# A change to a kernel

A Trainium2 kernel in raw Bass. Each change is traced through the code before it is run; then its result is given, and at the end why.

## The inputs

From the reference program:

~~~python
kernel_name = 'mk_audio_tower_d2_tok_audfeat512_r4_f5960c'
~~~

The reference program's inputs, by name, type and shape:

~~~text
x: float32 [16, 375, 128]
L0_tok_Wl: float32 [124, 128]
L0_tok_bl: float32 [124]
L0_tok_bias: float32 [128]
L0_tok_Wc: float32 [512, 128, 31]
L0_tok_bc: float32 [512]
L0_tok_W2: float32 [128, 512]
L0_tok_b2: float32 [128]
L0_attn_gamma: float32 [128]
L0_attn_beta: float32 [128]
L0_attn_w_qkv: float32 [1536, 128]
L0_attn_b_qkv: float32 [1536]
L0_attn_w_pos: float32 [512, 128]
L0_attn_w_out: float32 [128, 512]
L0_attn_b_out: float32 [128]
L0_attn_u_bias: float32 [8, 64]
L0_attn_v_bias: float32 [8, 64]
L0_ffn_gate_w: float32 [8, 128]
L0_ffn_w1: float32 [8, 256, 128]
L0_ffn_w2: float32 [8, 128, 256]
L0_ffn_sg_gate: float32 [256, 128]
L0_ffn_sg_up: float32 [256, 128]
L0_ffn_sg_down: float32 [128, 256]
L1_attn_w_in: float32 [384, 128]
L1_attn_b_in: float32 [384]
L1_attn_w_out: float32 [128, 128]
L1_attn_b_out: float32 [128]
L1_ffn_gate_w: float32 [64, 128]
L1_ffn_gate_b: float32 [64]
L1_ffn_w1: float32 [64, 128, 64]
L1_ffn_w3: float32 [64, 128, 64]
L1_ffn_w2: float32 [64, 64, 128]
~~~

## The kernel

This version passes the check below. Parts that the changes do not touch are left out, as marked.

~~~python
from contextlib import ExitStack
import numpy as np
import concourse.bass as bass
from concourse import mybir
F32 = mybir.dt.float32
F16 = mybir.dt.float16
BF16 = mybir.dt.bfloat16
U32 = mybir.dt.uint32
ALU = mybir.AluOpType
ACT = mybir.ActivationFunctionType
AX = mybir.AxisListType
B, T, C = 16, 375, 128
TAPS = 31
TOK = T - TAPS + 1
J = 3
A = TOK // J
# ... lines 17 to 20 left out
TW = TT + TAPS - 1
TP = TILES * TT
BROW = TW * HEADS_T
HID = 512
OC = HID // 128
H0, DH = 8, 64
E0, F0 = 8, 256
E1, F1, CAP = 64, 64, 256
# ... lines 29 to 34 stand in the diff
ALPHA = 1.6732632423543772848170429916717
LAMBDA = 1.0507009873554804934193349852946
EPS = 1e-5
UNITS = H0 * J
NE = 8
FILLS = 8
NHID = 2 * (E0 + 1)
PAIRS = H0 // 2
# ... lines 43 to 50 left out
PRODUCTS = [(0, (0, 1, 2, 3)), (2, (0, 2)), (1, (0, 1)), (4, (2, 3)), (3, (1, 3)),
            (5, (0,)), (6, (2,)), (7, (1,)), (8, (3,))]
GROUPS = [(0, 1), (2, 3), (4,), (5, 6), (7, 8)]
NPROD = len(PRODUCTS)
# ... lines 55 to 80 left out
def unit(u):
# ... lines 82 to 189 left out
    for use, _ in uses:
# ... lines 191 to 193 left out
BANKS = 5
# ... lines 195 to 198 left out
C_USES = [("group", o, n) for o in range(OC) for n in range(len(GROUPS))] + [("w2", r) for r in range(2)]
# ... lines 200 to 221 left out
def pair_of(x):
    return x // 2 if isinstance(x, int) else Index(x.reg, x.off // 2, 1)
def parity(x):
    return (x if isinstance(x, int) else x.off) % 2
# ... lines 226 to 228 left out
        at = lambda n: back(b, -n) if have(n) else None
        self.b, self.parity = b, parity(b)
# ... lines 231 to 234 left out
        self.before = "first" if isinstance(b, int) and b == 1 else "full"
# ... lines 236 to 238 left out
def build(nc, dram, out, per):
    ctx = ExitStack()
    totals, named = {}, {}
    def sb(name, shape, dt=F32):
        return ctx.enter_context(nc.sbuf_tensor(name, shape, dt))
    class Signal:
        def __init__(self, name, each=1, by=1, primed=0):
            self.h, self.name, self.by, self.primed = ctx.enter_context(nc.semaphore(name)), name, by, primed
            self.each = each if each else per.get(name, 1)
            named[name] = self
        def at(self, b, k):
            return times(b, self.each * self.by) + (k + self.primed) * self.by
    with ctx:
        ident = sb("ident", [128, 128])
# ... lines 253 to 289 left out
        tokens = sb("tokens", [A, J])
# ... lines 291 to 351 left out
        area_h = sb("area_h", [128, 8 * TOK + 2 * TOK + NP * TOK])
# ... lines 353 to 375 left out
        gsum = sb("gsum", [A, J])
# ... lines 377 to 383 left out
        rows = [sb(f"rows{i}", [A, J, ROW]) for i in range(2)]
        sc = sb("sc", [A, J, E1])
# ... lines 386 to 391 left out
        mr = sb("mr", [A, J, E1])
        sel = sb("sel", [A, J, E1], BF16)
        carry = sb("carry", [A, E1])
        pos = sb("pos", [A, J, E1])
        slot_i = [sb(f"slot_i{i}", [A, J * 8], U32) for i in range(2)]
        W = [ctx.enter_context(nc.psum_tensor(f"W{i}", [128, 512], F32)) for i in range(BANKS)]
        L = ctx.enter_context(nc.psum_tensor("L", [128, 512], F32))
        Cb = [ctx.enter_context(nc.psum_tensor(f"Cb{i}", [128, 512], F32)) for i in range(2)]
        s_first = ctx.enter_context(nc.semaphore("logit_weights_loaded"))
        s_tokw = ctx.enter_context(nc.semaphore("tok_weights_loaded"))
        s_curw = ctx.enter_context(nc.semaphore("layer_weights_loaded"))
        s_stage = [ctx.enter_context(nc.semaphore(f"conv_stage_loaded{i}")) for i in range(3)]
        s_pad = ctx.enter_context(nc.semaphore("pads_zeroed"))
        s_zero = ctx.enter_context(nc.semaphore("band_zeroed"))
        s_held = ctx.enter_context(nc.semaphore("pool_held"))
        s_bandz = ctx.enter_context(nc.semaphore("band_dram_zeroed"))
        s_sum = ctx.enter_context(nc.semaphore("filter_sums_ready"))
        s_hi = ctx.enter_context(nc.semaphore("conv_hi_ready"))
        s_lo = ctx.enter_context(nc.semaphore("conv_lo_ready"))
        s_store = [ctx.enter_context(nc.semaphore(f"filters_stored{i}")) for i in range(SETUP_RING)]
        s_ident = ctx.enter_context(nc.semaphore("half_identity_ready"))
        s_set = ctx.enter_context(nc.semaphore("setup_dve_step"))
        s_pos = ctx.enter_context(nc.semaphore("setup_pos_ready"))
        s_posu = ctx.enter_context(nc.semaphore("setup_pos_used"))
        s_bias = ctx.enter_context(nc.semaphore("score_biases_ready"))
        s_off = ctx.enter_context(nc.semaphore("score_offsets_ready"))
        s_setup = ctx.enter_context(nc.semaphore("setup_done"))
        s_split = ctx.enter_context(nc.semaphore("split_weights_loaded"))
        s_whi = ctx.enter_context(nc.semaphore("layer_hi_ready"))
        s_vb = ctx.enter_context(nc.semaphore("value_bias_projected"))
        s_fill = ctx.enter_context(nc.semaphore("slots_emptied"))
# ... lines 423 to 438 left out
        xh_ready = [Signal("xh_ready"), Signal("late_xh_ready", 2), Signal("mix_xh_ready")]
# ... lines 440 to 462 left out
        y_added = Signal("y_added", E0 + 1)
# ... lines 464 to 472 left out
        step_main = Signal("dve_step_main", None)
        step_mix = Signal("dve_step_mix", None)
        step_late = Signal("dve_step_late", None)
        step_tok = Signal("dve_step_tok", None)
        rows_sent = [Signal(f"rows_sent{i}", J * 8, 16, primed=1 - i) for i in range(2)]
# ... lines 478 to 489 left out
        step_conv = Signal("dve_step_conv", None)
        step_seq = Signal("dve_step_phases", None)
# ... lines 492 to 502 left out
        def wait_freed(eng, ro, use):
# ... lines 504 to 516 left out
            sig = named[name]
            eng.wait_ge(sig.h, sig.at(back(ro.b, ago + behind), k))
# ... lines 519 to 531 left out
        filters_d = nc.dram_tensor("filters_dram", (CHUNKS, C, 2 * KT * 128), F16, kind="Internal").ap()
        band_skew = [bass.AP(tensor=band_d.tensor, offset=r * TILES * TT * BROW,
                             ap=[[BROW + HEADS_T, TT], [TT * BROW, TILES], [1, LK]]) for r in range(2)]
        band_rows = [band_d[r].rearrange("i t n -> t i n") for r in range(2)]
        first_loads = [(wlT, dram["wlT"]), (tok_bl, dram["tok_bl"].partition_broadcast(TT)),
                       (tok_mask, dram["tok_mask"])]
        tok_loads = [(ident, dram["ident"]), (tok_bias, dram["tok_bias"]), (conv_b, dram["conv_b"]),
                     (w2T, dram["w2T"]), (b2, dram["b2"].partition_broadcast(A))]
        layer_loads = [(beta, dram["beta"]),
                       (q_b, dram["q_b"]), (k_b, dram["k_b"]), (v_b, dram["v_b"]), (peT, dram["peT"]), (wposT, dram["wposT"]), (woT, dram["woT"]), (bo, dram["bo"].partition_broadcast(A)),
                       (gate0T, dram["gate0T"]), (w2eT, dram["w2eT"]),
                       (sdT, dram["sdT"]), (winT, dram["winT"]),
                       (bin_row, dram["bin_row"].partition_broadcast(A)),
                       (bo1, dram["bo1"].partition_broadcast(A)),
                       (gate1_b, dram["gate1_b"].partition_broadcast(A)), (tri_f, dram["tri"])]
        prime_loads = [(slot_base, dram["slot_base"]), (uv, dram["uv"]), (tokens, dram["tokens"]),
                       (gamma, dram["gamma"]), (kvmask, dram["kvmask"]), (wo1T, dram["wo1T"]),
                       (gate1T, dram["gate1T"]), (bin_col, dram["bin_col"])]
        def ap(x):
            return x if isinstance(x, bass.AP) else x.ap()
        areas = [area_k[:, :], qv[:, :], area_h[:, :]]
        used = [0] * 3
        def carve(area, n):
            used[area] += n
            assert used[area] <= areas[area].shape[1]
            return areas[area][:, used[area] - n:used[area]]
        e_rows = [carve(0, 2 * ROW).rearrange("p (c n) -> p c n", c=2) for _ in range(NE)]
        e_w13 = [carve(0, 2 * F1) for _ in range(NE)]
        e_w2 = [carve(0, C)[0:F1, :] for _ in range(NE)]
        e_y = [carve(1, 2 * C).rearrange("p (c n) -> p c n", c=2) for _ in range(NE)]
        e_idx = [carve(1, 2).bitcast(U32) for _ in range(NE)]
        e_xT = [carve(1, CAP) for _ in range(2)]
# ... lines 564 to 570 stand in the diff
        t_th = Signal("t_tanh", NE)
        t_s = Signal("t_step", None)
        t_h = Signal("t_h_ready", NE)
        t_yps = Signal("t_y_full", NE)
        t_y = Signal("t_y_ready", NE)
        t_out = [Signal(f"t_added{i}", 2, 16, primed=1) for i in range(NE)]
        t_sum = ctx.enter_context(nc.semaphore("sums_joined"))
        sum_rows = -(-(NTOK + CAP) // CAP) * CAP
        odd_d = nc.dram_tensor("odd_sum_dram", (sum_rows, C), F32, kind="Internal").ap()
        sums = [out, odd_d]
        up_bank = W[3:] + Cb
# ... lines 582 to 585 left out
        def filter_of(i, half):
            o, (_, phase) = i // NPROD, PRODUCTS[i % NPROD]
            if len(phase) == 4:
                return f_p
            if phase in ((0, 2), (1, 3)):
                return f_ab[:, :, phase[0] * 128:(phase[0] + 1) * 128]
            if len(phase) == 2:
                return f_cd[:, :, phase[0] * 64:phase[0] * 64 + 128]
            return phases[STAGE_OF[o]][:, :, phase[0], :]
# ... lines 595 to 597 left out
        def wait_filter(eng, i):
            o, phase = i // NPROD, PRODUCTS[i % NPROD][1]
            if len(phase) == 1:
                wait_raw(eng, o)
            else:
                eng.wait_ge(s_sum, 3 * o + (3 if phase in ((0, 1), (2, 3)) else 2))
# ... lines 604 to 608 left out
        def _(sp):
            def load_turned(tb):
                if not (isinstance(tb, int) and tb == 0):
                    sp.wait_ge(lg_full.h, lg_full.at(back(tb, 1), 1))
                src = bass.AP(tensor=xTp.tensor, offset=times(tb, C * TP), ap=[[TP, C], [1, TP]])
                sp.dma_start(x_T[:, :], src).then_inc(xT_loaded.h, 16)
            def load_windows(tb):
                if not (isinstance(tb, int) and tb == 0):
                    sp.wait_ge(tok_full.h, tok_full.at(back(tb, 1), len(TOK_USE)))
                src = bass.AP(tensor=xpad.tensor, offset=times(tb, (TP + 30) * C),
                              ap=[[C, TW], [TT * C, TILES], [1, C]])
                sp.dma_start(x_win[:, :, :], src).then_inc(xw_loaded.h, 16)
            def write_bands(tb):
                sp.wait_ge(taps_ready.h, taps_ready.at(tb, 1))
                sp.dma_start(band_skew[parity(tb)], lg[:, :, :]).then_inc(band_out.h, 16)
            def read_band(tb, t):
                if t == 0:
                    sp.wait_ge(band_out.h, band_out.at(tb, 1))
                if t >= 2:
                    sp.wait_ge(tok_full.h, tok_full.at(tb, 1 + TOK_USE.index(f"bT{t - 2}")))
                sp.dma_start(band[:, t % 2, :], band_rows[parity(tb)][:, t, :]).then_inc(band_in[t % 2].h, 16)
            load_turned(0)
            for dst, src in first_loads:
                sp.dma_start(ap(dst) if not isinstance(dst, bass.AP) else dst, src).then_inc(s_first, 16)
            sp.wait_ge(s_zero, 1)
            for rows_d in band_rows:
                for t in range(0, TILES, 2):
                    sp.dma_start(rows_d[:, t:t + 2, :], band[:, :, :]).then_inc(s_bandz, 16)
            load_windows(0)
            load_turned(1)
            for dst, src in tok_loads:
                sp.dma_start(ap(dst) if not isinstance(dst, bass.AP) else dst, src).then_inc(s_tokw, 16)
            load_turned(2)
            sp.wait_ge(s_bandz, 64)
# ... lines 643 to 664 left out
            every_batch(sp, iteration)
            def load_rows(pr, i):
                sp.dma_start(e_rows[i], slots_e[pr * NE + i]).then_inc(t_load[i].h, 16)
            def load_weights(pr, i):
                e = pr * NE + i
                sp.dma_start(e_w13[i][:, 0:F1], dram["w1e"][e]).then_inc(t_load[i].h, 16)
                sp.dma_start(e_w13[i][:, F1:], dram["w3e"][e]).then_inc(t_load[i].h, 16)
                sp.dma_start(e_w2[i], dram["w2e"][e]).then_inc(t_load[i].h, 16)
            slots_e = slots_d.rearrange("(e c p) n -> e p c n", c=2, p=128)
# ... lines 674 to 681 stand in the diff
                for i in range(NE):
                    sp.wait_ge(t_y.h, t_y.at(pr - 1, i + 1))
                    load_rows(pr, i)
                    load_weights(pr, i)
        @block.gpsimd
        def _(pool):
            pool.memset(minus_half[:, :], -0.5)
# ... lines 689 to 691 left out
            def load_raw(o):
                pool.dma_start(stage[STAGE_OF[o]][:, 0:TAPS * 128], dram["wc"][o]).then_inc(s_stage[STAGE_OF[o]], 16)
            pool.wait_ge(s_bandz, 64)
            load_raw(0)
            for sig, (dst, src) in zip(t_out, prime_loads):
                pool.dma_start(ap(dst), src).then_inc(sig.h, 16)
            pool.dma_start(out[NTOK:, :], dram["empty_slots"][:, 0:C]).then_inc(h3_stored.h, 16)
# ... lines 699 to 706 left out
            for name in "wqT", "wkT", "wvT", "w1T", "sgT", "suT":
                n = dram[name].shape[1]
                pool.dma_start(w_stage[:, at:at + n], dram[name]).then_inc(s_split, 16)
                at += n
            def empty_slots(n):
                first = n * (E1 // FILLS)
                ins = pool.dma_start(slots_d.rearrange("(e s) n -> e (s n)", e=E1)[first:first + E1 // FILLS, :],
                                     dram["empty_slots"].rearrange("s n -> (s n)").unsqueeze(0)
# ... lines 715 to 717 left out
                else:
                    ins.then_inc(rows_sent[0].h, 16)
# ... lines 720 to 733 left out
            def add_expert(f, e):
                pool.wait_ge(y_scaled.h, y_scaled.at(f, e + 1))
                pool.tensor_tensor(h1[:, :], h1[:, :], xh[2][:, :, :].rearrange("p j c -> p (j c)"), ALU.add)\
                    .then_inc(y_added.h, 1)
            def scatter(b, first, n):
                pool.wait_ge(rows_ready.h, rows_ready.at(b, 1))
                hold()
                for m in range(first, first + n):
                    pool.indirect_dma_start(
                        out=slots_d, out_offset=bass.IndirectOffsetOnAxis(ap=slot_i[parity(b)][:, m:m + 1], axis=0),
                        in_=rows[parity(b)][:, m // 8, :], in_offset=None, bounds_check=SLOTS - 1, oob_is_err=False)\
                        .then_inc(rows_sent[parity(b)].h, 16)
            SENDS = J * 8
            def iteration(ro):
# ... lines 748 to 759 left out
                if ro.send is not None:
                    store_rows(ro.send)
                    if isinstance(ro.send, int) and ro.send == 0:
                        pool.wait_ge(s_fill, 16 * (FILLS - 1))
                        pool.wait_ge(rows_sent[0].h, 16)
                        pool.wait_ge(h3_stored.h, 16)
                for e in range(E0):
# ... lines 767 to 770 left out
                    if ro.send is not None:
                        scatter(ro.send, e * SENDS // E0, SENDS // E0)
# ... lines 773 to 778 left out
                if ro.next is not None:
                    power(ro.next, 1, 0)
            power(0, 1, 0)
            every_batch(pool, iteration)
            store_rows(B - 2)
            scatter(B - 2, 0, 4)
            power(B - 1, 1, 1)
            scatter(B - 2, 4, 10)
# ... lines 787 to 793 stand in the diff
                pool.wait_ge(t_y.h, t_y.at(pr, i + 1))
                if i >= 2:
                    pool.wait_ge(t_out[i - 2].h, t_out[i - 2].at(pr, 2))
                else:
                    pool.wait_ge(t_out[i + NE - 2].h, t_out[i + NE - 2].at(pr, 0))
                hold()
                for c in range(2):
                    pool.indirect_dma_start(
                        out=sums[i % 2], out_offset=bass.IndirectOffsetOnAxis(ap=e_idx[i][:, c:c + 1], axis=0),
                        in_=e_y[i][:, c, :], in_offset=None, bounds_check=NTOK + CAP - 1, oob_is_err=True,
                        compute_op=ALU.add).then_inc(t_out[i].h, 16)
            with pool.Fori(0, E1 // NE) as pr:
                for i in range(NE):
                    add_rows(pr, i)
            for i in range(NE):
                pool.wait_ge(t_out[i].h, t_out[i].at(E1 // NE - 1, 2))
            wide = 2048
            flat = lambda x: x[0:NTOK, :].rearrange("t c -> (t c)").rearrange("(r n) -> r n", n=wide)
# ... lines 812 to 814 left out
        def _(pe):
            def mm(o, l, r, start=True, stop=True):
                return pe.matmul(o, l, r, start=start, stop=stop)
# ... lines 818 to 849 left out
            def conv(k, begin, end):
                first_pair = isinstance(k, int) and k == 0
                for n in range(begin, end):
# ... lines 853 to 857 left out
                    if n == 0 or WORK[n - 1][1] != i:
                        if GROUPS[g][0] == i:
                            at = C_USES.index(("group", o, g))
                            if at >= 2:
                                _, was, which = C_USES[at - 2]
# ... lines 863 to 899 left out
            def late(b, unit, tb):
# ... lines 901 to 903 left out
                if use == "ln3":
# ... lines 905 to 908 left out
                    else:
                        pe.wait_ge(y_ready.h, y_ready.at(B - 1, TILES))
                    pe.wait_ge(xh_ready[1].h, xh_ready[1].at(b, 1))
# ... lines 912 to 937 left out
                elif use == "ln4":
                    pe.wait_ge(xh_ready[1].h, xh_ready[1].at(b, 2))
# ... lines 940 to 952 left out
            def step(ro, use, what):
                bank, full, _ = bank_of(ro, use)
# ... lines 955 to 1035 left out
            def iteration(ro):
                if ro.a is not None:
                    pe.wait_ge(xh_ready[0].h, xh_ready[0].at(ro.a, 1))
                    step(ro, ("ln", 1), lambda w: turn(w, xh[0]))
                conv_at(ro, 0)
                if ro.f is not None:
                    pe.wait_ge(o_ready.h, o_ready.at(ro.f, PAIRS))
                    if ro.before == "first":
                        for sig, n, m in zip(w_full, W_PER, W_AT["first"][1]):
                            if n > m:
                                pe.sem_inc(sig.h, n - m)
# ... lines 1047 to 1051 left out
                for r, use in enumerate(PROJ):
# ... lines 1053 to 1055 left out
                    if ro.f is not None and r == ro.order.ln2:
                        pe.wait_ge(xh_ready[2].h, xh_ready[2].at(ro.f, 1))
# ... lines 1058 to 1098 left out
            def positions():
                pe.wait_ge(s_curw, 16 * len(layer_loads))
                pe.wait_ge(lg_taken.h, lg_taken.at(4, 1))
                for g in range(H0 // 2):
                    mm(W[g][:, 0:TOK], wposT[:, g * 128:(g + 1) * 128], peT).then_inc(s_pos, 1)
                for c in range(4):
                    last = mm(W[4][0:A, 0:C], v_b[:, c:c + 1].to_broadcast((128, A)), woT[:, c, :],
                              start=(c == 0), stop=(c == 3))
                last.then_inc(s_vb, 1)
            def score_offsets(first):
                pe.wait_ge(s_posu, PAIRS)
                for h in range(first, first + PAIRS):
# ... lines 1111 to 1113 left out
                    mm(W[h % PAIRS][0:A, 0:TOK], vmu[half, g:g + 1].to_broadcast((DH, A)), posb[g][half, :]).then_inc(s_pos, 1)
            for c in range(CHUNKS):
# ... lines 1116 to 1122 left out
                conv(0, FIRST_OF[c], FIRST_OF[c + 1])
            score_offsets(0)
            for r in range(2):
                tok_out(0, r)
            score_offsets(PAIRS)
            pe.wait_ge(s_setup, 1)
            pe.wait_ge(s_off, H0)
            pe.wait_ge(s_ident, 1)
            every_batch(pe, iteration)
            for n in range(LATE_PARTS):
# ... lines 1133 to 1141 stand in the diff
                if i >= 4:
                    pe.wait_ge(t_h.h, t_h.at(pr, i - 3))
                mm(up_bank[i % 4][0:F1, 0:CAP], e_w13[i][:, 0:F1], e_xT[i % 2])
                mm(up_bank[i % 4][0:F1, CAP:], e_w13[i][:, F1:], e_xT[i % 2]).then_inc(t_hps.h, 1)
            def expert_down(pr, i):
                pe.wait_ge(t_h.h, t_h.at(pr, i + 1))
                if i >= 2:
                    pe.wait_ge(t_y.h, t_y.at(pr, i - 1))
                for c in range(2):
                    last = mm(y_bank[i % 2][:, c * C:(c + 1) * C], e_h[i % 4][:, c * 128:(c + 1) * 128], e_w2[i])
                last.then_inc(t_yps.h, 1)
            def experts(pr, lag):
                for i in range(0, NE + lag, 2):
                    for k in i, i + 1:
                        if k < NE:
# ... lines 1157 to 1160 left out
                    for k in i, i + 1:
                        if k < NE:
                            expert_up(pr, k)
            experts(0, 2)
            with pe.Fori(1, E1 // NE) as pr:
                experts(pr, 4)
        @block.scalar
        def _(act):
# ... lines 1169 to 1171 left out
            def tok_band(tb, n):
                act.wait_ge(tok_full.h, tok_full.at(tb, 1 + n))
                t = n // 2
                if n == 0 and not (isinstance(tb, int) and tb < 2):
                    act.wait_ge(y_split.h, y_split.at(back(pair_of(tb), 1), 1))
# ... lines 1177 to 1233 left out
            def late(b, unit):
# ... lines 1235 to 1237 left out
                act.activation(sc[:, :, :], L[0:A, 0:J * E1], ACT.Exp, scale=-1.0).then_inc(gate1_exp.h, 1)
# ... lines 1239 to 1243 left out
            def scaled(ro, e):
# ... lines 1245 to 1247 left out
                else:
                    act.wait_ge(y_added.h, y_added.at(ro.f, e))
# ... lines 1250 to 1318 left out
            def copy_positions(g):
# ... lines 1320 to 1322 left out
                act.activation(posb[g], W[g][:, 0:TOK], ACT.Identity, bias=k_b[:, g:g + 1], scale=WS).then_inc(s_posu, 1)
            def copy_offsets(first):
# ... lines 1325 to 1327 left out
                for h in range(first, first + PAIRS):
                    act.wait_ge(s_pos, PAIRS + h + 1)
                    act.activation(offset_of[:, h, :], W[h % PAIRS][0:A, 0:TOK], ACT.Copy).then_inc(s_off, 1)
            tok_exp(0)
            act.wait_ge(s_tokw, 16 * len(tok_loads))
            act.activation(ident_h[:, :], ident[0:A, 0:A], ACT.Copy).then_inc(s_ident, 1)
# ... lines 1334 to 1349 left out
            for dst, src in layer_loads:
                act.dma_start(ap(dst) if not isinstance(dst, bass.AP) else dst, src).then_inc(s_curw, 16)
# ... lines 1352 to 1375 left out
            for n in range(LATE_PARTS):
                late(B - 1, n)
            def expert_xT(pr, i):
                act.wait_ge(t_xps.h, t_xps.at(pr, i + 1))
                act.activation(e_xT[i % 2], W[i % 2][:, 0:CAP], ACT.Copy).then_inc(t_xT.h, 1)
            def expert_tanh(pr, i):
                act.wait_ge(t_hps.h, t_hps.at(pr, i + 1))
                act.activation(e_th[i % 4], up_bank[i % 4][0:F1, 0:CAP], ACT.Tanh, scale=0.5).then_inc(t_th.h, 1)
            def experts(pr):
                for i in range(0, NE, 2):
# ... lines 1386 to 1390 left out
            with act.Fori(1, E1 // NE) as pr:
                experts(pr)
        @block.vector
        def _(dve):
            class Chain:
                def __init__(self, sig):
                    self.sig, self.b, self.n = sig, 0, 0
                def start(self, b):
                    self.b, self.n = b, 0
                def link(self, ins):
                    self.n += 1
# ... lines 1402 to 1409 stand in the diff
            def tok_softmax(nb, part):
                if part == 0:
                    tok.start(nb)
                    dve.wait_ge(lg_full.h, lg_full.at(nb, 1))
                    if not (isinstance(nb, int) and nb == 0):
                        dve.wait_ge(band_out.h, band_out.at(nb, 0))
                    dve.tensor_tensor(lg[:, :, :], logits_bank(nb)[0:TT, 0:TILES * LK].rearrange("p (i n) -> p i n", i=TILES),
                                      tok_mask[:, :, :], ALU.add).then_inc(lg_taken.h, 1)
                    dve.wait_ge(lg_taken.h, lg_taken.at(nb, 1))
                    tok.link(dve.tensor_reduce(flat(lmax), by_head, AX.X, ALU.max))
                elif part == 1:
                    dve.tensor_tensor(by_head, by_head, over_taps(lmax), ALU.subtract).then_inc(lg_sub.h, 1)
                elif part == 2:
                    dve.wait_ge(lg_exp.h, lg_exp.at(nb, 1))
                    tok.link(dve.tensor_reduce(flat(lsum), by_head, AX.X, ALU.add))
                    tok.link(dve.reciprocal(lsum[:, :], lsum[:, :]))
                else:
                    dve.tensor_tensor(by_head, by_head, over_taps(lsum), ALU.mult).then_inc(taps_ready.h, 1)
            def phases_of_y(k, part):
                now, later = y_phases[:, :, :, 0:ML], y_phases[:, :, :, 1:ML + 1]
                two = lambda x: x.to_broadcast((C, 2, 2, ML))
                if part == 0:
                    phase.start(k)
                    first = 2 * k if isinstance(k, int) else Index(k.reg, 2 * k.off, 2)
                    for r in range(2):
                        dve.wait_ge(y_ready.h, y_ready.at(back(first, -r), TILES))
                    dve.tensor_tensor(seq_of[1][1], now[:, 1:3], two(now[:, 3:4]), ALU.subtract)
                    dve.tensor_tensor(seq_of[2][1], later[:, 0:2], two(now[:, 3:4]), ALU.subtract)
                elif part == 1:
                    phase.link(dve.tensor_tensor(dif, y_phases[:, 0:3:2, :, 0:ML + 1],
                                                 y_phases[:, 1:2, :, 0:ML + 1].to_broadcast((C, 2, 2, ML + 1)), ALU.subtract))
# ... lines 1441 to 1510 left out
            def norm_rows(b, n, src, g):
# ... lines 1512 to 1516 left out
                ins.then_inc(xh_ready[g].h, 1)
            def split_x(dst, x, link, ready):
                link(dve.tensor_copy(dst[:, 0, :], x[:, :]))
                dve.tensor_tensor(dst[:, 1, :], x[:, :], dst[:, 0, :], ALU.subtract).then_inc(ready.h, 1)
# ... lines 1521 to 1531 left out
            def late(b, unit):
# ... lines 1533 to 1543 left out
                elif unit == 1:
                    norm_var(1, link)
                elif unit == 2:
# ... lines 1547 to 1551 left out
                elif use == "q1":
                    dve.tensor_tensor(qT1, L[:, 0:TOK].rearrange("c (j a) -> c j a", j=J),
                                      bin_col[:, :].unsqueeze(2).to_broadcast((C, J, A)), ALU.add)\
# ... lines 1555 to 1559 left out
                elif use == "kv":
                    dve.tensor_tensor(kv, L[:, 0:C], kvmask[:, :], ALU.mult).then_inc(kv_ready.h, 1)
                elif use == "g":
                    dve.tensor_copy(G, L[:, 0:C]).then_inc(g_ready.h, 1)
                    h2v = h2[:, :].rearrange("p (j c) -> p j c", j=J)
                    link(dve.tensor_tensor(h2v, h2v, bo1[:, :].unsqueeze(1).to_broadcast((A, J, C)), ALU.add))
                elif use == "out1":
                    dve.wait_ge(h3_stored.h, h3_stored.at(b, 0))
                    dve.tensor_tensor(h3[:, :], L[0:A, 0:J * C], h2[:, :], ALU.add).then_inc(h3_ready.h, 1)
                elif unit == 10:
                    dve.wait_ge(h3_ready.h, h3_ready.at(b, 1))
                    norm_sums(h3[:, :], 1, link)
                    norm_var(1, link)
                elif unit == 12:
                    if not (isinstance(b, int) and b < 2):
                        dve.wait_ge(rows_sent[parity(b)].h, rows_sent[parity(b)].at(pair_of(b), 0))
# ... lines 1576 to 1581 stand in the diff
                    link(dve.reciprocal(sc[:, :, :], sc[:, :, :]))
                    link(dve.tensor_tensor(ss3, sc[:, :, :], gate1_b[:, :].unsqueeze(1).to_broadcast((A, J, E1)), ALU.add))
                elif unit == 16:
                    dve.tensor_tensor(tlo[:, :, :], ss[:, :, 0:4], ss[:, :, 4:8], ALU.min)
                    link(dve.tensor_tensor(thi[:, :, :], ss[:, :, 0:4], ss[:, :, 4:8], ALU.max))
                    for w in (2, 1):
                        dve.tensor_tensor(tmi[:, :, 0:w], thi[:, :, 0:w], thi[:, :, w:2 * w], ALU.min)
                        link(dve.tensor_tensor(tlo[:, :, 0:w], tlo[:, :, 0:w], tlo[:, :, w:2 * w], ALU.max))
                        link(dve.tensor_tensor(thi[:, :, 0:w], thi[:, :, 0:w], thi[:, :, w:2 * w], ALU.max))
                        link(dve.tensor_tensor(tlo[:, :, 0:w], tlo[:, :, 0:w], tmi[:, :, 0:w], ALU.max))
                    link(dve.tensor_tensor(gl[:, :].unsqueeze(2), thi[:, :, 0:1], tlo[:, :, 0:1], ALU.add))
                elif unit == 17:
                    choose(gl[:, :], 4, link)
                elif unit == 18:
                    dve.tensor_scalar(gpen[:, :], chosen[:, :], 1.0, 1e30, ALU.subtract, ALU.mult)
                    link(dve.tensor_tensor(ss[:, :, :], ss[:, :, :], chosen[:, :].unsqueeze(2).to_broadcast((A, J * 8, 8)), ALU.mult))
                    link(dve.tensor_tensor(ss[:, :, :], ss[:, :, :], gpen[:, :].unsqueeze(2).to_broadcast((A, J * 8, 8)), ALU.add))
                elif unit == 19:
# ... lines 1600 to 1603 left out
                elif unit == 20:
                    hold()
                    for j in range(J):
                        ins = dve.match_replace(mr[:, j, :], top[:, j, :], ss3[:, j, :], -3e30)
                    link(ins)
                    dve.tensor_tensor(sel[:, :, :], mr[:, :, :], ss3, ALU.not_equal).then_inc(sel_ready.h, 1)
                    dve.wait_ge(sel_ready.h, sel_ready.at(b, 1))
                elif unit == 21:
# ... lines 1612 to 1631 stand in the diff
                    link(ins)
                    dve.tensor_scalar(slot_i[parity(b)][:, :], top[:, :, :].rearrange("p j k -> p (j k)"), -1.0,
                                                    float(SLOTS), ALU.mult, ALU.add).then_inc(rows_ready.h, 1)
            gl3 = gl[:, :].rearrange("p (j g) -> p j g", g=8)
            spread8 = lambda x: x[:, :].unsqueeze(2).to_broadcast((A, J, 8))
            def gate_logits(ro):
                bank = wait_full(dve, ro, ("gate0", 0))
                dve.tensor_copy(gl[:, :], bank[0:A, 0:J * E0]).then_inc(gate_taken.h, 1)
                dve.wait_ge(gate_taken.h, gate_taken.at(ro.f, 1))
                choose(gl[:, :], 2, mix.link)
                mix.link(dve.tensor_reduce(gmx[:, :], gl3, AX.X, ALU.max))
                dve.tensor_tensor(gl3, gl3, spread8(gmx), ALU.subtract).then_inc(gexp_in.h, 1)
            def gate_weights(ro):
                dve.wait_ge(gexp_out.h, gexp_out.at(ro.f, 1))
                mix.link(dve.tensor_tensor(comb[:, :], chosen[:, :], gl[:, :], ALU.mult))
                mix.link(dve.tensor_reduce(gsum[:, :], comb[:, :].rearrange("p (j g) -> p j g", g=8), AX.X, ALU.add))
                mix.link(dve.reciprocal(gsum[:, :], gsum[:, :]))
                c3 = comb[:, :].rearrange("p (j g) -> p j g", g=8)
                dve.scalar_tensor_tensor(c3, c3, 0.5 / WS, spread8(gsum), ALU.mult, ALU.mult).then_inc(comb_ready.h, 1)
                dve.wait_ge(comb_ready.h, comb_ready.at(ro.f, 1))
            def hidden(ro, n):
# ... lines 1653 to 1657 left out
                if e < E0:
                    bank = wait_full(dve, ro, ("hid", n))
                    dve.scalar_tensor_tensor(dst, th[:, n % 2, :], 1.0, bank[:, 0:TOK], ALU.add, ALU.mult)\
                        .then_inc(hid_ready.h, 1)
                else:
# ... lines 1663 to 1665 left out
                    dve.tensor_tensor(dst, bank[:, 0:TOK], sgate, ALU.mult).then_inc(hid_ready.h, 1)
# ... lines 1667 to 1673 left out
            def mixed(ro, e):
                bank = wait_full(dve, ro, ("Y", e))
                if ro.kind != "last":
                    dve.wait_ge(y_added.h, y_added.at(ro.f, E0))
# ... lines 1678 to 1682 left out
                ins.then_inc(y_added.h, 1)
                dve.wait_ge(y_added.h, y_added.at(ro.f, e + 1))
            def first_norm(b, part):
                own = h0[:, parity(b), :]
                if part == 0:
                    main.start(b)
                    dve.wait_ge(h0_ready.h, h0_ready.at(pair_of(b), parity(b) + 1))
# ... lines 1690 to 1693 left out
            def iteration(ro):
                own = h0[:, ro.parity, :]
# ... lines 1696 to 1718 left out
                for r, use in enumerate(PROJ):
# ... lines 1720 to 1724 left out
                    if ro.a is not None and r > 0 and name == "q":
                        bank = wait_full(dve, ro, ("q", n))
                        dve.wait_ge(q_hi_ready.h, q_hi_ready.at(ro.a, n + 1))
                        dve.scalar_tensor_tensor(Q[:, 1, n, :], bank[:, 0:TOK], q_b[:, n:n + 1], Q[:, 0, n, :],
                                                 ALU.add, ALU.subtract).then_inc(q_ready.h, 1)
                    name, n = PROJ[r - 2] or (None, 0)
                    if ro.a is not None and r > 1 and name == "k":
                        dve.wait_ge(k_hi_ready.h, k_hi_ready.at(ro.a, n + 1))
                        dve.tensor_tensor(K[:, 1, n, :], th[:, n % 2, :], K[:, 0, n, :], ALU.subtract).then_inc(k_ready.h, 1)
# ... lines 1734 to 1746 left out
                for s in range(STEPS):
# ... lines 1748 to 1750 left out
                    if ro.a is not None and g is not None:
# ... lines 1752 to 1755 left out
                        dve.scalar_tensor_tensor(prec_hl[:, 1, pair, :], prec[:, pair, :], CS, prec_hl[:, 0, pair, :],
                                                 ALU.mult, ALU.subtract).then_inc(prec_ready.h, 1)
# ... lines 1758 to 1776 left out
                    if ro.a is not None and g is not None:
                        dve.wait_ge(sums_spread.h, sums_spread.at(ro.a, g + 1))
                        bank = wait_full(dve, ro, ("O", g))
                        dve.tensor_tensor(OT[:, g, :], bank[:, 0:TOK], sums_b[:, :], ALU.mult).then_inc(o_ready.h, 1)
# ... lines 1781 to 1791 left out
            def split_filter(i):
                dve.wait_ge(s_hi, i + 1)
                hi, lo = (setup_tile(i)[:, x, :].rearrange("p (k n) -> p k n", k=KT) for x in range(2))
                dve.scalar_tensor_tensor(lo, filter_of(i, 1), CS, hi, ALU.mult, ALU.subtract).then_inc(s_lo, 1)
            def weights_low():
                dve.wait_ge(s_whi, 1)
                dve.scalar_tensor_tensor(w_hl[:, 1, :], w_stage, WS, w_hl[:, 0, :], ALU.mult, ALU.subtract).then_inc(s_setup, 1)
            def biases():
                dve.wait_ge(s_curw, 16 * len(layer_loads))
                for sig in t_out:
                    dve.wait_ge(sig.h, 16)
# ... lines 1803 to 1806 left out
                dve.tensor_scalar(k_b[:, :], k_b[:, :], WS, None, ALU.mult).then_inc(s_bias, 1)
# ... lines 1808 to 1865 left out
            every_batch(dve, iteration)
            for n in range(LATE_PARTS):
                late(B - 1, n)
            expert = Chain(t_s)
            def expert_h(pr, i):
                k = i % 4
                dve.wait_ge(t_th.h, t_th.at(pr, i + 1))
# ... lines 1873 to 1893 stand in the diff
            experts(0, 2)
            with dve.Fori(1, E1 // NE) as pr:
                experts(pr, 4)
    return totals
def pack(i):
    f = lambda a: np.ascontiguousarray(a)
    d = {}
    x = i["x"]
    pad = (TAPS - 1) // 2
    x = np.concatenate([x, np.zeros((1, T, C), np.float32)], axis=0)
    zrow = np.zeros((B + 1, pad, C), np.float32)
    xpad = np.concatenate([zrow, x, np.zeros((B + 1, TP - T, C), np.float32), zrow], axis=1)
# ... lines 1906 to 1910 left out
    t = np.arange(TP)[:, None] + np.arange(TAPS)[None, :] - pad
    ok = (t >= 0) & (t < T)
    mask = np.where(ok, 0.0, -1e30).astype(np.float32).reshape(TILES, TT, TAPS)
    d["tok_mask"] = f(np.repeat(mask.transpose(1, 0, 2)[..., None], HEADS_T, axis=3).reshape(TT, TILES, LK))
# ... lines 1915 to 1920 left out
    wq, wk, wv = np.split(i["L0_attn_w_qkv"], 3, axis=0)
    bq, bk, bv = np.split(i["L0_attn_b_qkv"], 3)
# ... lines 1923 to 1928 left out
    d["uv"] = f(np.concatenate([by_pair(i["L0_attn_u_bias"]), by_pair(i["L0_attn_v_bias"])], axis=1))
    rel = np.arange(TOK, dtype=np.float32)[:, None] - np.arange(C, dtype=np.float32)[None, :]
    freq = np.exp(-np.arange(0, 2 * C, 2, dtype=np.float32) * np.float32(np.log(10000.0) / C)).astype(np.float32)
    angle = (rel * freq[None, :]).astype(np.float32)
    pe = np.where(np.arange(C)[None, :] % 2 == 0, np.cos(angle), np.sin(angle)).astype(np.float32)
# ... lines 1934 to 1938 left out
    d["w1T"] = f(i["L0_ffn_w1"].reshape(E0 * F0, C).T)
    d["w2eT"] = f(i["L0_ffn_w2"].transpose(0, 2, 1).reshape(E0 * 2, 128, C).transpose(1, 0, 2))
    d["sgT"], d["suT"] = f(i["L0_ffn_sg_gate"].T), f(i["L0_ffn_sg_up"].T)
    d["sdT"] = f(i["L0_ffn_sg_down"].T.reshape(2, 128, C).transpose(1, 0, 2))
    d["winT"] = f(i["L1_attn_w_in"].T)
    d["bin_col"] = f(i["L1_attn_b_in"].reshape(3, C).T)
    d["bin_row"] = f(i["L1_attn_b_in"])
    d["kvmask"] = np.kron(np.eye(8, dtype=np.float32), np.full((16, 16), 0.25, np.float32))
    d["wo1T"] = f(i["L1_attn_w_out"].T)
    d["bo1"] = f(i["L1_attn_b_out"])
    d["gate1T"] = f(i["L1_ffn_gate_w"].T)
# ... lines 1950 to 1963 stand in the diff
    import concourse.bacc as bacc
    from concourse.bass_utils import run_bass_kernel_spmd
    arrays = {f"in_{k}": v for k, v in pack({k: np.asarray(v) for k, v in inputs.items()}).items()}
    def program(per):
        nc = bacc.Bacc("TRN2", target_bir_lowering=False, num_devices=1)
        dram = {k[3:]: nc.dram_tensor(k, v.shape, F32, kind="ExternalInput").ap() for k, v in arrays.items()}
        out = nc.dram_tensor("out", (NTOK + CAP, C), F32, kind="ExternalOutput").ap()
        return nc, build(nc, dram, out, per)
    _, per = program({})
# ... lines 1973 to 1975 left out
    return result.results[0]["out"][:NTOK].reshape(B, TOK, C)
~~~

## The check

Each version is built for the chip and then run in the instruction-level simulator with its race detector on. The run must end, and the outputs must be finite and agree with the reference within bounds. A version can fail by a data race, a semaphore race, a deadlock, NaN or inf, wrong values, a read of memory that it has not written, or a refusal by the build. The simulator fills memory that was never written with NaN and refuses most reads of bytes that still belong to an earlier tile.

## Change 1, to the kernel above

~~~diff
--- before.py
+++ after.py
@@ -29,6 +29,7 @@
 NTOK = B * TOK
 ROW = C + E1 + 1
 SLOTS = E1 * CAP
+MARK = NTOK + CAP
 CS = 2048.0
 WS = 16.0
 SCORE = 64 ** -0.5 / WS ** 2
@@ -564,7 +565,24 @@
         e_th = [carve(1, CAP)[0:F1, :] for _ in range(4)]
         e_s = carve(1, CAP)[0:F1, :]
         e_h = [carve(2, CAP)[0:F1, :] for _ in range(4)]
+        e_w = [carve(2, 2) for _ in range(NE)]
+        e_mark = [carve(2, 2) for _ in range(NE)]
+        halves = lambda n: carve(2, n // 2)[0:A, :].bitcast(F16)
+        slot_no = carve(2, CAP)[0:A, :]
+        slot_no_h = halves(CAP)
+        hot = [halves(J * CAP).rearrange("p (j n) -> p j n", j=J) for _ in range(4)]
+        x_last = halves(2 * J * C).rearrange("p (x j c) -> p x j c", x=2, j=J)
+        w_last = halves(2 * J * (E1 + NE)).rearrange("p (j x e) -> p j x e", j=J, x=2)
+        place_last = carve(2, J * (E1 + NE))[0:A, :].rearrange("p (j e) -> p j e", j=J)
+        few_w = halves(J * (2 * NE + 2)).rearrange("p (j n) -> p j n", j=J)[:, :, 0:2 * NE + 1]
+        few_at = carve(2, J * NE)[0:A, :].rearrange("p (j e) -> p j e", j=J)
+        FEW = 2 * NE + 1
         t_load = [Signal(f"t_loaded{i}", 4, 16) for i in range(NE)]
+        t_slots = ctx.enter_context(nc.semaphore("slot_numbers_loaded"))
+        t_few = Signal("t_few_ready", 1)
+        t_last = Signal("t_last_batch_step", None)
+        t_hot = Signal("t_hot_ready", NE)
+        t_sel = Signal("t_row_tails_taken", NE)
         t_xps = Signal("t_x_turned", NE)
         t_xT = Signal("t_xT_ready", NE)
         t_hps = Signal("t_h_full", NE)
@@ -674,8 +692,11 @@
             sp.wait_ge(o_ready.h, o_ready.at(B - 1, PAIRS))
             for i in range(NE):
                 load_weights(0, i)
-            for sig in rows_sent:
-                sp.wait_ge(sig.h, sig.at(B // 2 - 1, J * 8))
+            sp.wait_ge(y_added.h, y_added.at(B - 1, E0 + 1))
+            sp.dma_start(slot_no, dram["slot_numbers"].partition_broadcast(A)).then_inc(t_slots, 16)
+            for b in B - 3, B - 2:
+                sig = rows_sent[parity(b)]
+                sp.wait_ge(sig.h, sig.at(pair_of(b), J * 8))
             for i in range(NE):
                 load_rows(0, i)
             with sp.Fori(1, E1 // NE) as pr:
@@ -787,7 +808,6 @@
             power(B - 1, 2, 1)
             scatter(B - 2, 14, SENDS - 14)
             store_rows(B - 1)
-            scatter(B - 1, 0, SENDS)
             pool.wait_ge(h3_stored.h, h3_stored.at(B - 1, 1))
             pool.wait_ge(t_sum, 16)
             def add_rows(pr, i):
@@ -1133,9 +1153,22 @@
                 late(B - 1, n, None)
             turn_bank, y_bank = W[0:2], [W[2], L]
             def expert_in(pr, i):
+                bank = turn_bank[i % 2]
                 pe.wait_ge(t_load[i].h, t_load[i].at(pr, 4))
+                if i >= 2 or not isinstance(pr, int):
+                    pe.wait_ge(t_sel.h, t_sel.at(pr, i - 1))
+                pe.wait_ge(t_hot.h, t_hot.at(pr, i + 1))
                 for c in range(2):
-                    last = pe.transpose(turn_bank[i % 2][:, c * 128:(c + 1) * 128], e_rows[i][:, c, 0:C], ident[:, :])
+                    tail = bank[:, CAP + c * FEW:CAP + (c + 1) * FEW]
+                    for j in range(J):
+                        mm(tail, hot[i % 4][:, j, c * 128:(c + 1) * 128], few_w[:, j, :], start=(j == 0), stop=(j == J - 1))
+                for c in range(2):
+                    x = bank[:, c * 128:(c + 1) * 128]
+                    mm(x, e_rows[i][:, c, 0:C], ident[:, :], start=True, stop=False)
+                    for j in range(J):
+                        for n in range(2):
+                            last = mm(x, x_last[:, n, j, :], hot[i % 4][:, j, c * 128:(c + 1) * 128],
+                                      start=False, stop=(j == J - 1 and n == 1))
                 last.then_inc(t_xps.h, 1)
             def expert_up(pr, i):
                 pe.wait_ge(t_xT.h, t_xT.at(pr, i + 1))
@@ -1402,8 +1435,8 @@
                     totals[self.sig.name] = max(totals.get(self.sig.name, 0), self.n)
                     ins.then_inc(self.sig.h, 1)
                     dve.wait_ge(self.sig.h, self.sig.at(self.b, self.n))
-            main, mix, late_chain, tok, conv, phase = [
-                Chain(s) for s in (step_main, step_mix, step_late, step_tok, step_conv, step_seq)]
+            main, mix, late_chain, tok, conv, phase, last_chain = [
+                Chain(s) for s in (step_main, step_mix, step_late, step_tok, step_conv, step_seq, t_last)]
             by_head = lg[:, :, :].rearrange("p i (k h) -> p i h k", h=HEADS_T)
             flat = lambda x: x[:, :].rearrange("p (i h) -> p i h", h=HEADS_T)
             over_taps = lambda x: flat(x).unsqueeze(3).to_broadcast((TT, TILES, HEADS_T, TAPS))
@@ -1576,6 +1609,16 @@
                     norm_rows(b, 2, h3[:, :], 1)
                 elif use == "ln4":
                     dve.tensor_copy(xTs[1][:, :], L[:, 0:TOK]).then_inc(xT_ready[1].h, 1)
+                    if b == B - 1:
+                        own = rows[parity(b)][:, :, 0:C]
+                        dve.wait_ge(xh_ready[1].h, xh_ready[1].at(b, 2))
+                        last_chain.start(0)
+                        last_chain.link(dve.tensor_copy(x_last[:, 0], own))
+                        dve.tensor_tensor(x_last[:, 1], own, x_last[:, 0], ALU.subtract)
+                        dve.memset(place_last[:, :, E1:], 0.0)
+                        last_chain.link(dve.memset(w_last[:, :, :, E1:], 0.0))
+                        dve.wait_ge(t_slots, 16)
+                        last_chain.link(dve.tensor_copy(slot_no_h, slot_no))
                 elif unit == 15:
                     dve.wait_ge(gate1_exp.h, gate1_exp.at(b, 1))
                     link(dve.tensor_scalar(sc[:, :, :], sc[:, :, :], 1.0, None, ALU.add))
@@ -1612,20 +1655,30 @@
                     link(dve.tensor_tensor(sc[:, :, :], sc[:, :, :], sel[:, :, :], ALU.mult))
                     link(dve.tensor_reduce(gsum[:, :], sc[:, :, :], AX.X, ALU.add))
                     link(dve.reciprocal(gsum[:, :], gsum[:, :]))
-                    dve.scalar_tensor_tensor(rows[parity(b)][:, :, C:C + E1], sc[:, :, :], 2.5,
-                                             gsum[:, :].unsqueeze(2).to_broadcast((A, J, E1)), ALU.mult, ALU.mult)
-                    link(dve.tensor_copy(rows[parity(b)][:, :, C + E1], tokens[:, :]))
-                    link(dve.tensor_scalar(tokens[:, :], tokens[:, :], float(TOK), None, ALU.add))
+                    own = rows[parity(b)][:, :, C:C + E1]
+                    ins = dve.scalar_tensor_tensor(own, sc[:, :, :], 2.5,
+                                                   gsum[:, :].unsqueeze(2).to_broadcast((A, J, E1)), ALU.mult, ALU.mult)
+                    if b == B - 1:
+                        last_chain.link(ins)
+                        last_chain.link(dve.tensor_copy(w_last[:, :, 0, 0:E1], own))
+                        last_chain.link(dve.tensor_tensor(w_last[:, :, 1, 0:E1], own, w_last[:, :, 0, 0:E1], ALU.subtract))
+                        dve.tensor_copy(few_w[:, :, 2 * NE], tokens[:, :])
+                    else:
+                        link(dve.tensor_copy(rows[parity(b)][:, :, C + E1], tokens[:, :]))
+                        link(dve.tensor_scalar(tokens[:, :], tokens[:, :], -float(TOK), None, ALU.add))
                 elif use == "count":
                     link(dve.tensor_tensor(pos[:, :, :], L[0:A, 0:J * E1].rearrange("p (j e) -> p j e", j=J),
                                            carry[:, :].unsqueeze(1).to_broadcast((A, J, E1)), ALU.add))
                     dve.tensor_tensor(carry[:, :], L[0:A, J * E1:(J + 1) * E1], carry[:, :], ALU.add)\
                         .then_inc(counted.h, 1)
                     link(dve.scalar_tensor_tensor(mr[:, :, :], pos[:, :, :], float(CAP), sel[:, :, :], ALU.is_lt, ALU.mult))
+                    if b == B - 1:
+                        last_chain.link(dve.scalar_tensor_tensor(place_last[:, :, 0:E1], pos[:, :, :], 1.0, mr[:, :, :], ALU.add, ALU.mult))
+                        return
                     link(dve.tensor_tensor(pos[:, :, :], slot_base[:, :].unsqueeze(1).to_broadcast((A, J, E1)), pos[:, :, :],
                                            ALU.subtract))
                     link(dve.tensor_tensor(pos[:, :, :], pos[:, :, :], mr[:, :, :], ALU.mult))
-                elif unit == 23:
+                elif unit == 23 and b != B - 1:
                     hold()
                     for j in range(J):
                         ins = dve.max(top[:, j, :], pos[:, j, :])
@@ -1873,21 +1926,52 @@
                 expert.link(dve.scalar_tensor_tensor(e_s, e_th[k], 1.0, up_bank[k][0:F1, 0:CAP], ALU.add, ALU.mult))
                 dve.tensor_tensor(e_h[k], up_bank[k][0:F1, CAP:], e_s, ALU.mult).then_inc(t_h.h, 1)
                 dve.wait_ge(t_h.h, t_h.at(pr, i + 1))
+            def expert_few(pr):
+                ids = bass.ds(pr * NE, NE)
+                dve.tensor_copy(few_w[:, :, 0:2 * NE].rearrange("p j (x e) -> p j x e", x=2), w_last[:, :, :, ids])
+                dve.tensor_copy(few_at, place_last[:, :, ids]).then_inc(t_few.h, 1)
+                dve.wait_ge(t_few.h, t_few.at(pr, 1))
+            def expert_hot(pr, i):
+                if i >= 4 or not isinstance(pr, int):
+                    dve.wait_ge(t_xps.h, t_xps.at(pr, i - 3))
+                for j in range(J):
+                    n = i % NE
+                    ins = dve.tensor_scalar(hot[i % 4][:, j, :], slot_no_h, few_at[:, j, n:n + 1], None, ALU.is_equal)
+                ins.then_inc(t_hot.h, 1)
+            def expert_tail(pr, i):
+                dve.wait_ge(t_xT.h, t_xT.at(pr, i + 1))
+                tails = (W[0], W[1])[i % 2][:, CAP:CAP + 2 * FEW].rearrange("p (c n) -> p c n", c=2)
+                expert.link(dve.tensor_reduce(e_w[i], tails[:, :, i:2 * NE:NE], AX.X, ALU.add))
+                w = e_rows[i][:, :, bass.ds(pr * NE + (C + i), 1)]
+                dve.tensor_tensor(e_w[i].unsqueeze(2), e_w[i].unsqueeze(2), w, ALU.add)
+                dve.tensor_tensor(e_mark[i], tails[:, :, 2 * NE], e_rows[i][:, :, C + E1], ALU.max).then_inc(t_sel.h, 1)
             def expert_y(pr, i):
+                dve.wait_ge(t_sel.h, t_sel.at(pr, i + 1))
                 dve.wait_ge(t_out[i].h, t_out[i].at(pr, 0))
                 dve.wait_ge(t_yps.h, t_yps.at(pr, i + 1))
-                dve.tensor_copy(e_idx[i], e_rows[i][:, :, C + E1])
+                dve.tensor_scalar(e_idx[i], e_mark[i], -1.0, float(MARK), ALU.mult, ALU.add)
                 y = (W[2], L)[i % 2]
                 for c in range(2):
-                    w = e_rows[i][:, c, bass.ds(pr * NE + (C + i), 1)]
-                    ins = dve.tensor_scalar(e_y[i][:, c, :], y[:, c * C:(c + 1) * C], w, 0.5, ALU.mult, ALU.mult)
+                    ins = dve.tensor_scalar(e_y[i][:, c, :], y[:, c * C:(c + 1) * C], e_w[i][:, c:c + 1], 0.5, ALU.mult, ALU.mult)
                 ins.then_inc(t_y.h, 1)
             def experts(pr, lag):
                 expert.start(pr)
+                if isinstance(pr, int):
+                    expert_few(pr)
+                    for k in range(2):
+                        expert_hot(pr, k)
                 for i in range(0, NE + lag, 2):
+                    for k in i + 2, i + 3:
+                        if k == NE:
+                            expert_few(pr + 1)
+                        if k < NE + 2:
+                            expert_hot(pr, k)
                     for k in i - lag, i - lag + 1:
                         if k >= 0:
                             expert_y(pr, k)
+                    for k in i, i + 1:
+                        if k < NE:
+                            expert_tail(pr, k)
                     for k in i, i + 1:
                         if k < NE:
                             expert_h(pr, k)
@@ -1950,14 +2034,15 @@
     d["gate1_b"] = f(i["L1_ffn_gate_b"])
     d["w1e"], d["w3e"], d["w2e"] = f(i["L1_ffn_w1"]), f(i["L1_ffn_w3"]), f(i["L1_ffn_w2"])
     d["slot_base"] = np.broadcast_to(SLOTS - CAP * np.arange(E1, dtype=np.float32), (A, E1)).copy()
-    d["tokens"] = (np.arange(A)[:, None] * J + np.arange(J)[None, :]).astype(np.float32)
+    d["tokens"] = (MARK - np.arange(A)[:, None] * J - np.arange(J)[None, :]).astype(np.float32)
     a = np.arange(A)
     tri = np.stack([a[:, None] < a[None, :], a[:, None] <= a[None, :], np.ones((A, A), bool)], axis=1)
     d["tri"] = tri.astype(np.float32)
     d["ident"] = np.eye(128, dtype=np.float32)
     empty = np.zeros((CAP, ROW), np.float32)
-    empty[:, C + E1] = NTOK + np.arange(CAP)
+    empty[:, C + E1] = MARK - NTOK - np.arange(CAP)
     d["empty_slots"] = empty
+    d["slot_numbers"] = np.arange(1, CAP + 1, dtype=np.float32)
     d["zero_rows"] = np.zeros(-(-(NTOK + CAP) // CAP) * CAP // 128 * C, np.float32)
     return d
 def kernel(**inputs):
~~~

### Trace

1. Hunks in order.
- Constants: `MARK = NTOK + CAP`.
- Tiles and signals: new slices carved from `area_h` (`e_w`, `e_mark`, `slot_no`, `slot_no_h`, `hot`, `x_last`, `w_last`, `place_last`, `few_w`, `few_at`), and new semaphores `t_slots`, `t_few`, `t_last`, `t_hot`, `t_sel`.
- SP: a `slot_no` load after `y_added`; the `rows_sent` waits become batches 13 and 14.
- Pool: `scatter(B - 1, 0, SENDS)` removed.
- PE: `expert_in` becomes matmuls into columns 0:290 of W[0]/W[1].
- DVE chain list: `last_chain` added.
- DVE late: units ln4, 21, count and 23 treat B-1 apart; `tokens` counts down.
- DVE experts: `expert_few`, `expert_hot`, `expert_tail`, a new `expert_y`, a new loop order.
- pack: `tokens`, `empty`, `slot_numbers`.

2. Does `area_h` hold the carves? `e_h` is 4*256 = 1024 columns. Then 16+16+256+128+1536+384+216+216+27+24 brings it to 3843. `area_h` has 10*345 + NP*345 columns, and 3843 needs NP of at least 2. NP's value is left out. Which late buffers alias `area_h` is also left out, so nothing is concluded about the early `slot_no` write beyond its wait `y_added.at(B - 1, E0 + 1)`.

3. Are the marks exact in F16? NTOK is 16*345 = 5520 and MARK is 5776. `tokens` falls by 345 for each of batches 0 to 14, so at B-1 it is 5776-5175-t = 601-t, from 257 to 601. F16 holds those integers exactly. Empty marks are 256 down to 1. `ALU.max` therefore picks the last batch's token over the empty mark, and an occupied row's mark over a tail of zero. `e_idx` is MARK minus the mark, which returns the token number or NTOK+k. The indices close as right.

4. Are the slots right? `place_last` is (pos+1)*mr, from 1 to 256, or 0 when unused. `slot_numbers` runs from 1 to 256, so 0 matches nothing. The dropped scatter is replaced by the one-hot product. The last group `expert_few(8)` reads columns 64:72, which the memsets of `place_last[:, :, E1:]` and `w_last[:, :, :, E1:]` wrote. No unwritten byte is read there.

5. Do the semaphores of the removed scatter still add up? SP waits `rows_sent[1]` at pair_of(13)=6 with 24 sends and `rows_sent[0]` at pair 7 with 24. Batches 13 and 14 make both. Unit 12 of batch 15 waits `rows_sent[1].at(7, 0)`, met by odd batches 1 to 13. No printed wait needs a send of batch 15.

6. PSUM groups in `expert_in`: each tail is a complete start/stop group of three matmuls, then each x block is one complete group of seven. The Trainium skill's PSUM page says a `first_mm` clears written bits of the whole bank, not data. Since no two groups are open at once, the finished columns stay. Columns end at 256+34 = 290, inside one bank. Shapes: `hot` [115,128] transposed times `few_w` [115,17] gives [128,17]; `x_last` [115,128] transposed times `hot` gives [128,128]. Operands are F16 with F16 or fp32 with fp32. These are legal.

7. Who frees W[i % 2]? PE waits `t_sel.at(pr, i - 1)`, so `expert_tail(i-2)` has read the tails. `expert_tail` itself waits `t_xT.at(pr, i + 1)`, so ScalarE has left the bank before DVE enters. For a register pr with i=0 the count is 8pr-1, the tail of expert 6 of the previous group. The bank exchange is ordered.

8. Who frees `hot[i % 4]`? `expert_hot(pr, i)` waits `t_xps.at(pr, i - 3)`, the completion of expert i-4. For i=8 that is count 5, expert 4. For pr=1, i=2 it is 8-1 = 7, expert 6 of group 0. The ring of four is guarded.

9. Who frees `few_w`? It is a single buffer. DVE writes it in `expert_few` with `dve.tensor_copy(few_w[:, :, 0:2 * NE]...`, and PE reads it in every `expert_in` through `few_w[:, j, :]`. `expert_few` holds no wait before that write; its only wait is its own `t_few`. The question is whether PE has finished experts 6 and 7 of group pr when `expert_few(pr + 1)` runs.

10. Group 0 by hand on DVE. Before the loop: few(0), hot 0 and 1. i=0: hot 2, 3; tails 0, 1; h 0, 1. i=2: hot 4, 5; y 0, 1; tails 2, 3; h 2, 3. i=4: hot 6 (waits `t_xps` 3), hot 7 (waits 4); y 2, 3; tails 4, 5 (wait `t_xT` 5, 6); h 4, 5 (wait `t_th` 5, 6). i=6: k=8 equals NE, so `expert_few(1)` runs first, ahead of `expert_hot(0, 8)` and of tails 6 and 7.
The strongest facts DVE holds then are `t_xT` 6 and `t_th` 6. `t_th` 6 follows `t_hps` 6, which is `expert_up(5)`. None of them implies `t_xps` 7 or 8.

11. PE at that time: the printed frame pairs i and i+1, with `expert_up` of 4, 5 in the trip i=4. Four lines of that frame are left out, including the `expert_in` call; under `for k in i, i + 1` it falls to trip 6 for experts 6 and 7. Its waits are `t_load`, `t_sel` 5 and 6 (tails 4 and 5), and `t_hot` 7 and 8, all raised by DVE in i=4. So PE's tail matmuls of experts 6 and 7 and DVE's overwrite are both free to go after i=4. `expert_hot(0, 8)` waits for `t_xps` 5 only, and it stands after the overwrite anyway.

12. Could a release in the other direction close it? A wait that would prove expert 7 done is `t_xT` 8 in `expert_tail(0, 7)`, later in the same DVE trip. The same order recurs in each Fori trip, where y 2, 3 also come after the copy. With no ordering, PE could also read weights of group pr+1 for experts 6 and 7, which gives wrong routing weights. `few_at` is safe, since only DVE reads it and hot 6, 7 were issued before `expert_h(5)`, whose `t_h` increment DVE waits for ahead of the copy.

13. Deadlock check: in(0) needs hot 0, made before the loop; in(2) needs tail 0, which needs only in(0) and ScalarE; hot 8 needs in(4). No cycle shows. `e_rows` is reused only after `t_y`, which follows `expert_tail` on DVE.

14. Weighing: indices, values, PSUM groups and the `hot` ring hold. The rewrite of `few_w` for the next eight experts is ordered against none of the reads by experts 6 and 7 of the current eight, on each group from 0 on. The forecast is that the race detector stops on `few_w`, PE read against DVE write. Wrong weights are possible on some timings but come behind it. The remaining doubt lies in the hidden PE loop lines and the `area_h` aliases.

Verdict before the run: it fails with a data race (chance of passing: 13 in 100).

### Result

The version failed with a data race.

~~~text
RaceCondition: Single-core race (core 0)
WRITE(area_h) without proper synchronization with prior op READ(area_h) which is PE instruction #14436, but this WRITE is only synchronized with PE instructions through #14412.
Prior Instruction I-20102 :  PE Matmult out=[dt.float32@W1_set+273:[[512, 128], [1, 17]]] in=[dt.float16@area_h_set+7584:[[9660, 115], [1, 17]], dt.float16@area_h_set+5312:[[9660, 115], [1, 128]]] start_tensor_calc=True stop_tensor_calc=False tile_size=(128, 128) tile_position=(0, 0) 
Current Instruction I-33617 : DVE TensorCopy wait:S[t_h_ready]>=6 out=[dt.float16@area_h_set+7584:[[9660, 115], [18, 3], [1, 16]]] in=[dt.float16@area_h_set+6728:[[9660, 115], [72, 6], [1, 8]]] 
~~~

## Trying a fix

Steps 9 to 12 found it: I-33617 rewrites `few_w` at `area_h_set+7584` while I-20102, PE #14436, a tail matmul into W1 at 273, reads it; DVE is ordered only through #14412. A repair can wait for expert 7's `t_xps` before `expert_few(pr + 1)`.

~~~diff
--- before.py
+++ after.py
@@ -1964,4 +1964,5 @@
                     for k in i + 2, i + 3:
                         if k == NE:
+                            dve.wait_ge(t_xps.h, t_xps.at(pr, NE))
                             expert_few(pr + 1)
                         if k < NE + 2:
~~~

The new wait counts 8 turns per group, so every PE read of `few_w` has ended before the copy. Experts 6 and 7 need `t_sel` 5 and 6 and `t_hot` 7 and 8 of their group, all given in the DVE's trip 4, so no cycle shows. The next `t_xps` increment needs a later tail or `t_hot` value, hence follows the wait. A later fault in groups 1 to 7 or in the values could still be hidden, but none shows in the printed lines. Chance of passing: 83 in 100.

The patched version passed the check.

The pass confirms that waiting for `t_xps` at `NE` before the refill removes the race, with no deadlock or wrong values in the simulator; the patched version was not run on a chip. It cures the fault: the copy now follows expert 7's matmuls. It also orders more than the copy: the vector engine's later work in trip 6 stands behind that wait. Two alternating `few_w` buffers would be another place to mend.

## Why change 1 failed

The rule is that a rewrite of a buffer needs a wait proving that its last reader on another engine has completed. It rests on the message and on the Trainium skill's overview: engines synchronize only through semaphores. Before the change there was no `few_w`; DVE took the weights from `e_rows` itself, reloaded only after `t_y`. A chip could give experts 6 and 7 the next group's weights (not run).

The trace in hindsight. The forecast was right, for the right cause. Steps 9 to 11 decided it. One detail of step 11 is false: `t_load` is raised by the loads that SP starts, not by DVE in i=4; the conclusion does not depend on it. The recount of step 2 gives 3843, and the message's row of 9660 halves is 4830 columns, so NP is 4 and the carves fit. Step 11 placed `expert_in(6)` and `expert_in(7)` by left-out PE lines; the gap of 24 from #14412 to #14436 fits it, likely the 20 matmuls of `expert_in(6)` and the first four of `expert_in(7)`. The aliases of `area_h` in step 2 also rested on left-out lines; the patched version settles them for the simulator only. The trace named no separate second fault.

To carry over. When a software-pipelined loop prefetches the next group into a single buffer read by another engine, check that the refill stands after a wait proving the last reader of the current group, here expert 7, has completed.
